# A change to a kernel

A Trainium2 kernel in raw Bass. Each change is traced through the code before it is run; then its result is given, and at the end why.

## The inputs

From the reference program:

~~~python
kernel_name = 'mk_sandwich_d1_jaxref_r8_712bd5'
~~~

The reference program's inputs, by name, type and shape:

~~~text
L0_attn_feature: float32 [4, 1024, 128]
L0_attn_wq_w: float32 [128, 128]
L0_attn_wq_b: float32 [128]
L0_attn_w2_w: float32 [128]
L0_attn_w2_b: float32 [1]
L0_attn_ln_g: float32 [128]
L0_attn_ln_b: float32 [128]
L0_ffn_Wq: float32 [128, 128]
L0_ffn_bq: float32 [128]
L0_ffn_Wk: float32 [128, 128]
L0_ffn_bk: float32 [128]
L0_ffn_Wv: float32 [128, 128]
L0_ffn_bv: float32 [128]
L0_ffn_Wo: float32 [128, 128]
L0_ffn_bo: float32 [128]
L0_ffn_Wg: float32 [128, 8]
L0_ffn_bg: float32 [8]
L0_ffn_W1: float32 [8, 128, 512]
L0_ffn_b1: float32 [8, 512]
L0_ffn_W2: float32 [8, 512, 128]
L0_ffn_b2: float32 [8, 128]
L0_ffn_g1: float32 [128]
L0_ffn_be1: float32 [128]
L0_ffn_g2: float32 [128]
L0_ffn_be2: float32 [128]
~~~

## The kernel

This version passes the check below. Parts that the changes do not touch are left out, as marked.

~~~python
from contextlib import ExitStack
import numpy as np
import concourse.bass as bass
from concourse import mybir
F32 = mybir.dt.float32
BF16 = mybir.dt.bfloat16
U32 = mybir.dt.uint32
ALU = mybir.AluOpType
ACT = mybir.ActivationFunctionType
AX = mybir.AxisListType
P = 128
B, T, D = 4, 1024, 128
WIN = 64
L = 32
NK = T // L
NC = NK - WIN // L
ROW = WIN + 1
H, HD = 16, 8
HP = H // 2
E, FF = 8, 512
FC = FF // P
QT = T // P
HALF = T // 2
VH = HD + 1
NT = 2 * QT + E - 1
GROUP = 4
NG = -(-NT // GROUP)
# ... lines 28 to 32 left out
def window_attention(nc, io, xt, w, stacks, s_weights, moe_dram):
    ctx = ExitStack()
    with ctx:
# ... lines 36 to 52 left out
        std = sb("std", [P, NK])
        rstd = sb("rstd", [P, NK])
# ... lines 55 to 83 left out
        s_pace, s_pace_act = sem("s_pace"), sem("s_pace_act")
# ... lines 85 to 98 left out
        def _(sp):
# ... lines 100 to 107 left out
            xs_dram, _ = moe_dram
# ... lines 109 to 117 left out
        def _(pool):
# ... lines 119 to 157 left out
        def _(act):
# ... lines 159 to 191 left out
        def _(dve):
# ... lines 193 to 279 left out
        def _(pe):
# ... lines 281 to 328 left out
def middle(nc, io, xt, x1_dram, h_dram):
    ctx = ExitStack()
    with ctx:
# ... lines 332 to 339 left out
        std, rstd, shift = sb("std2", [P, NK]), sb("rstd2", [P, NK]), sb("shift2", [P, NK])
# ... lines 341 to 347 left out
        def wide(t):
            return t[:, :].unsqueeze(1).broadcast_to((P, GK, D))
# ... lines 350 to 356 left out
        def _(sp):
# ... lines 358 to 373 left out
        def _(act):
# ... lines 375 to 388 left out
        def _(pool):
# ... lines 390 to 394 left out
        def _(dve):
            for n in range(3):
                def statistics(g):
                    if n == 0:
                        dve.wait_ge(m_tanh, g + 1)
                        nc.vector.scalar_tensor_tensor(y[:, ks(g), :], y[:, ks(g), :], 1.0, f[:, ks(g), :], ALU.add,
                                                       ALU.mult).then_inc(m_y, 1)
                        dve.wait_ge(m_y, g + 1)
                    elif n == 1:
                        dve.wait_ge(m_scaled, g + 1)
                        nc.vector.tensor_tensor(y[:, ks(g), :], y[:, ks(g), :], wide(b_row), ALU.add)\
                            .then_inc(m_affine, 1)
                        dve.wait_ge(m_affine, g + 1)
                    else:
                        dve.wait_ge(m_norm, NK + GK * (g + 1))
                        nc.vector.tensor_tensor(x[:, ks(g), :], x[:, ks(g), :], y[:, ks(g), :], ALU.add)\
                            .then_inc(m_res, 1)
                        dve.wait_ge(m_res, g + 1)
                    src = x if n == 2 else y
                    for k in range(GK * g, GK * g + GK):
                        nc.vector.bn_stats(stats[:, k, :], src[:, k, :]).then_inc(m_stats, 1)
                    for k in range(GK * g, GK * g + GK):
                        dve.wait_ge(m_stats, NK * n + k + 1)
                        nc.vector.bn_aggr(mv[:, k, :], stats[:, k, :]).then_inc(m_var, 1)
                def factors(g):
                    dve.wait_ge(m_std, G * n + g + 1)
                    nc.vector.reciprocal(rstd[:, ks(g)], std[:, ks(g)]).then_inc(m_rstd, 1)
                    dve.wait_ge(m_rstd, G * n + g + 1)
                    nc.vector.scalar_tensor_tensor(shift[:, ks(g)], mv[:, ks(g), 0], -1.0, rstd[:, ks(g)], ALU.mult,
                                                   ALU.mult).then_inc(m_shift, 1)
# ... lines 425 to 440 left out
def load_constants(sp, w, io, arrived):
    def row(n):
        return io[n].rearrange("(a d) -> a d", a=1)
    def halves(n):
# ... lines 445 to 462 left out
def bank_uses(x):
    if x[0] == "T":
        x = x[1:]
    if x[0] == "YS":
        return int(ends_group(x[1]))
    return 0 if x[0] == "Y" and x[2] % 4 != 3 else BANK_USES.get(x[0], 0)
def ends_group(j):
    return j % GROUP == GROUP - 1 or j == NT - 1
def in_group(g):
# ... lines 472 to 549 stand in the diff
    for u in range(HP * QT):
        hp, kt = divmod(u, QT)
# ... lines 552 to 613 stand in the diff
            + [("ST", g, 1) for g in range(4)] + in_turn(0, FIRST_READY) + [("MN", 0), ("MT", 0)])
ST_DMAS = 4
def uses(steps):
    return sum(bank_uses(x) for x in steps)
# ... lines 618 to 652 left out
NORMS = [(1, 0)] + [x for s in range(2, B + 1) for x in ((s, 0), (s - 1, 1), (s - 1, 2))] + [(B, 1), (B, 2)]
AFFINE = [x for x in NORMS if x[1] < 2]
def second_layer(nc, io, w, stacks, ident, eps, x1_dram, h_dram, parts_dram, moe_dram):
    ctx = ExitStack()
    with ctx:
# ... lines 658 to 669 left out
        rest = sb("rest", [P, HALF])
# ... lines 671 to 681 left out
        xr, xa2, acc = sb("xr", [P, QT, D]), sb("xa", [P, 2, QT, D]), sb("acc", [P, QT, D])
# ... lines 683 to 688 left out
        slot_f, slot_u = sb("slot_f", [P, 2, QT]), sb("slot_u", [P, 2, 2 * QT], U32)
# ... lines 690 to 692 left out
        yg = sb("yg", [P, 2, QT, D])
# ... lines 694 to 704 left out
        xs_dram, ys_dram = moe_dram
        xt = aot
        stats, mv = sb("stats3", [P, QT, 6]), sb("mv3", [P, QT, 2])
        std, rstd = sb("std3", [P, QT]), sb("rstd3", [P, QT])
# ... lines 709 to 716 left out
        s_pace, s_pace_act, s_pace_pool = sem("s_pace2"), sem("s_pace_act2"), sem("s_pace_pool")
# ... lines 718 to 729 left out
        s_weighed = sem("s_weighed")
        s_hr, s_hrb, s_xr = sem("s_hr"), sem("s_hrb"), sem("s_xr")
        l_stats, l_var, l_std, l_rstd, l_norm, l_scale, l_affine = (
            sem(n) for n in ("l_stats", "l_var", "l_std", "l_rstd", "l_norm", "l_scale", "l_affine"))
        s_gate, s_gexp, s_comb, s_sum, s_added, s_fin, s_out = (
            sem(n) for n in ("s_gate", "s_gexp", "s_comb", "s_sum", "s_added", "s_fin", "s_out"))
        s_sel, s_place, s_slots, s_experts, s_bias = (
            sem(n) for n in ("s_sel", "s_place", "s_slots", "s_experts", "s_bias"))
        s_sent, s_fetched, s_mixed = sem("s_sent"), sem("s_fetched"), sem("s_mixed")
        s_xs, s_ys = [sem(f"s_xs{i}") for i in range(2)], [sem(f"s_ys{i}") for i in range(2)]
        s_w1 = sem("s_w1")
        s_hs, s_gs = sem("s_hs"), sem("s_gs")
# ... lines 742 to 746 left out
        def wide(t, n=QT):
            return t[:, :].unsqueeze(1).broadcast_to((P, n, t.shape[1]))
# ... lines 749 to 751 left out
        def norm_index(s, k):
            return NORMS.index((s, k))
        def group_loads(s, g):
            return 16 * (NG // 2 * (s - 1) + g // 2 + 1)
        def half_of(t, s):
            return t[:, s % 2, :, :]
# ... lines 758 to 765 left out
        def taken(engine, fill):
            engine.wait_ge(free_of(fill), fill.turn() + 1)
        def split(engine, compute, k, t, s, fills):
# ... lines 769 to 772 left out
            for fill in fills:
                taken(engine, fill)
                engine.sem_inc(s_pace, 1)
            compute.tensor_tensor(full[:, :], rot[:, 0, :], rot[:, 1, :], ALU.add).then_inc(s_r, 1)
            engine.wait_ge(s_r, n + 1)
            engine.sem_inc(s_pace, 1)
            compute.tensor_copy(out[0], full[:, :]).then_inc(s_split, 1)
            engine.wait_ge(s_split, 3 * n + 1)
            compute.tensor_tensor(rest[:, :], full[:, :], out[0], ALU.subtract).then_inc(s_split, 1)
            engine.wait_ge(s_split, 3 * n + 2)
            engine.sem_inc(s_pace, 1)
            compute.tensor_copy(out[1], rest[:, :]).then_inc(s_split, 1)
            engine.wait_ge(s_split, 3 * n + 3)
            compute.tensor_tensor(out[2], rest[:, :], out[1], ALU.subtract).then_inc(s_sp, 1)
        @block.sync
        def _(sp):
            at = {}
            def wait(semaphore, n):
                sp.wait_ge(semaphore, n)
                sp.sem_inc(s_pace, 1)
            def step(x, s, fill):
# ... lines 794 to 800 left out
                elif name == "XR":
                    sp.dma_start(xr[:, :, :], x1_dram[s - 1].rearrange("(q p) d -> p q d", p=P)).then_inc(s_xr, 16)
                elif name == "PO":
                    wait(s_sp, 4 * (s + 1) + 2 * x[1] + 2)
                    if not starts:
                        for g in range(4):
                            wait(s_st[g], 16 * ST_DMAS * (s + 1))
# ... lines 808 to 810 left out
                elif name == "ST":
                    g, ahead = x[1], x[2]
                    nb = s + ahead
                    for k in range(2):
                        wait(s_po[k], 16 * PARTS * (nb + 1))
                    if not starts:
                        wait(s_pv, 64 * (nb - 1) + 16 * (g + 1))
# ... lines 818 to 823 left out
                elif name == "MT":
                    hp = x[1]
                    wait(free, fill.turn() + 1)
                    for k, rows in enumerate((m_hi, m_lo)):
                        for par in range(2):
                            r = 64 * par + M_ROW + k
# ... lines 830 to 836 stand in the diff
                    g = x[1]
                    n = len(in_group(g))
                    wait(s_sent, 16 * 2 * QT * s)
                    old = at.get(("XS", g - 2 if g >= 2 else NG - 2 + g))
                    if old:
                        wait(free_of(old), old.turn() + 1)
                    sp.dma_start(xs[:, g % 2, 0:n, :], xs_dram[GROUP * g:GROUP * g + n].rearrange("j p d -> p j d"))\
                        .then_inc(s_xs[g % 2], 16)
                elif name == "YS" and ends_group(x[1]):
                    g = x[1] // GROUP
                    n = len(in_group(g))
                    if g < 2:
                        wait(s_fetched, 16 * 2 * QT * (s - 1))
                    wait(free, fill.turn() + 1)
                    sp.dma_start(ys_dram[GROUP * g:GROUP * g + n].rearrange("j p d -> p j d"), ys[:, g % 2, 0:n, :])\
                        .then_inc(s_ys[g % 2], 16)
            passes(sp, step)
        @block.gpsimd
        def _(pool):
# ... lines 856 to 869 left out
            at = {}
            def step(x, s, fill):
# ... lines 872 to 875 left out
                elif name == "Y" and x[2] % 4 == 3:
                    half = x[2] // 4
                    taken(pool, at["B2", half])
                    pool.sem_inc(s_pace_pool, 1)
                    taken(pool, fill)
                    to = acc[:, 4 * half:4 * half + 4, :]
                    nc.gpsimd.tensor_tensor(to, to, part[:, half, :, :], ALU.add).then_inc(s_weighed, 1)
                elif name == "HR":
# ... lines 884 to 903 stand in the diff
                    pool.sem_inc(s_pace_pool, 1)
                    if g == 0:
                        taken(pool, at["B2", 1])
                        pool.sem_inc(s_pace_pool, 1)
                    else:
                        pool.wait_ge(s_hs, 2 * NG * (s - 1) + 2 * g)
                        pool.sem_inc(s_pace_pool, 1)
                    for j in in_group(g):
                        e = pool.value_load(expert_u[0:1, j:j + 1], min_val=0, max_val=E - 1)
# ... lines 913 to 929 stand in the diff
            at = {}
            def step(x, s, fill):
                name, b, starts, zeroth = x[0], *which(s)
                bank, free = bank_of(fill), free_of(fill)
                at[x] = fill
                if name == "PRE":
                    filled(act, fill)
                    nc.scalar.copy(cols[:, :], bank[:, 0:4 + E * FC]).then_inc(free, 1)
                elif name == "B":
                    hp, kt, t = x[1:]
                    if t == 0 and not (zeroth and hp == 0 and kt < 2):
                        act.wait_ge(s_pv, 64 * s + 8 * hp + kt - 1)
                        act.sem_inc(s_pace_act, 1)
                    act.wait_ge(s_s2, 128 * s + 16 * hp + 2 * kt + t + 1)
                    nc.scalar.activation(pt[:, kt % 2, :, tokens(t)], pair[fill.pair][:, :, :], ACT.Exp,
                                         scale=SCALE).then_inc(s_exp, 1)
                elif name == "HH":
                    e, f = x[1:]
                    if e < 2 and f == 0:
                        for i in range(2):
                            act.wait_ge(s_ys[i], group_loads(B - 1, NG - 2 + i))
                            act.sem_inc(s_pace_act, 1)
                    act.wait_ge(s_hid, FC * e + f + 1)
                    nc.scalar.activation(hid[:, e % 2, f, :], pair[fill.pair][:, :, :].rearrange("p t k -> p (t k)"),
                                         ACT.Gelu, bias=cols[:, 4 + FC * e + f:5 + FC * e + f]).then_inc(s_gelu, 1)
                elif name == "HS":
                    tiles = [j for j in (2 * x[1], 2 * x[1] + 1) if j < NT]
                    g = tiles[0] // GROUP
                    if x[1] % 2 == 0:
                        end = at.get(("YS", GROUP * (g - 1) - 1 if g >= 2 else
                                      (NT - 1 if g else NT - len(in_group(NG - 1)) - 1)))
                        if end:
                            taken(act, end)
                            act.sem_inc(s_pace_act, 1)
                    act.wait_ge(s_bias, s)
                    act.sem_inc(s_pace_act, 1)
                    act.wait_ge(s_hs, 2 * NG * (s - 1) + x[1] + 1)
# ... lines 967 to 971 left out
                elif name == "XS":
                    n = len(in_group(x[1]))
                    filled(act, fill)
                    nc.scalar.copy(xst[:, x[1] % 2, 0:n * P], bank[:, 0:n * P]).then_inc(free, 1)
                elif name in ("HT", "AT", "XT"):
                    filled(act, fill)
                    to = {"HT": ht, "AT": aot, "XT": xt}[name]
# ... lines 979 to 985 stand in the diff
                elif name == "B2":
                    filled(act, fill)
                    nc.scalar.copy(acc[:, 4 * x[1]:4 * x[1] + 4, :],
                                   bank[:, :].rearrange("p (q d) -> p q d", q=4)).then_inc(free, 1)
                elif name == "LND":
                    act.wait_ge(l_var, QT * (norm_index(s, x[1]) + 1))
                    nc.scalar.activation(std[:, :], mv[:, :, 1], ACT.Sqrt, bias=eps[:, :]).then_inc(l_std, 1)
                elif name == "GE":
# ... lines 994 to 997 left out
        def _(dve):
            nc.vector.memset(va[:, :, :, HD:], 1.0).then_inc(s_setup, 1)
            nc.vector.memset(p_o[:, :], 0.0).then_inc(s_setup, 1)
            for k, n in enumerate(("Wq", "Wk")):
                a = w[n][:, :].rearrange("p (h t e) -> p h t e", h=H, t=2)
# ... lines 1003 to 1020 stand in the diff
            at = {}
            def chain(s, ins):
# ... lines 1023 to 1028 stand in the diff
                name, b, starts, zeroth = x[0], *which(s)
                bank, free = bank_of(fill), free_of(fill)
                at[x] = fill
                xa = half_of(xa2, s)
                if name == "A":
# ... lines 1034 to 1052 left out
                elif name == "Y" and x[2] % 4 == 3:
                    e, half = x[1], x[2] // 4
                    filled(dve, fill)
                    if e:
                        dve.wait_ge(s_weighed, 2 * e + half - 1)
                    nc.vector.tensor_tensor(part[:, half, :, :], bank.rearrange("p (q d) -> p q d", q=4),
                                            comb[:, 4 * half:4 * half + 4, e:e + 1].broadcast_to((P, 4, D)),
                                            ALU.mult).then_inc(free, 1)
# ... lines 1061 to 1064 left out
                elif name == "OT":
# ... lines 1066 to 1069 left out
                    nc.vector.reciprocal(rcp[:, :, :], o[:, :, :, HD]).then_inc(s_rc, 1)
                    dve.wait_ge(s_rc, 2 * u + 1)
                    for half in range(2):
# ... lines 1073 to 1077 left out
                        ins.then_inc(free if half else s_rc, 1)
                elif name == "V":
                    t = x[1]
                    filled(dve, fill)
                    nc.vector.tensor_tensor(
                        va[:, 4 * t:4 * t + 4, :, 0:HD], bank[:, :].rearrange("p (q h e) -> p q h e", q=4, h=H),
                        w["bv"][:, :].rearrange("p (h e) -> p h e", h=H).unsqueeze(1).broadcast_to((P, 4, H, HD)),
                        ALU.add).then_inc(free, 1)
                elif name == "QK":
# ... lines 1087 to 1090 left out
                    nc.vector.scalar_tensor_tensor(rot[:, i, :], bank, cols[:, 2 * k + i:2 * k + i + 1],
                                                   w[("cos", "sin")[i]][:, tokens(t)], ALU.add,
                                                   ALU.mult).then_inc(free, 1)
                    if starts and i:
                        split(dve, nc.vector, k, t, s, [at[(*x[:3], 0)], fill])
                elif name == "WO":
                    t = x[1]
                    filled(dve, fill)
                    dve.wait_ge(s_hrb, s)
                    if s > 2:
                        dve.wait_ge(s_out, 16 * (s - 2))
# ... lines 1102 to 1148 stand in the diff
                                            bank[:, 0:4 * E].rearrange("p (q e) -> p q e", q=4),
                                            wide(w["bg"], 4), ALU.add).then_inc(free, 1)
                elif name == "GA":
                    for t in range(2):
                        taken(dve, at["GL", t])
                    chain(s, nc.vector.reduce_max(mx[:, :], logit[:, :, :], AX.X))
                    chain(s, nc.vector.tensor_tensor(logit[:, :, :], logit[:, :, :], per_tile(mx[:, :]), ALU.subtract))
                elif name == "GB":
# ... lines 1157 to 1160 left out
                    dve.sem_inc(s_pace, 1)
                    for q in range(QT):
                        nc.vector.max(top[:, q, :], prob[:, q, :]).then_inc(s_sum, 1)
                elif name == "GC":
                    for q in range(QT):
                        dve.wait_ge(s_sum, 16 * (s - 1) + q + 1)
                        dve.sem_inc(s_pace, 1)
# ... lines 1168 to 1172 left out
                    for k in range(2):
                        nc.vector.tensor_tensor(pick[:, k, :, :], wide(expert), per_tile(idx_f[:, :, k]),
                                                ALU.is_equal).then_inc(s_comb, 1)
                        nc.vector.tensor_tensor(wk[:, s % 2, k, :], top[:, :, k], mx[:, :], ALU.mult).then_inc(s_comb, 1)
                    dve.wait_ge(s_comb, 7 * (s - 1) + 4)
                    nc.vector.tensor_tensor(sel[:, :, :], pick[:, 0, :, :], pick[:, 1, :, :], ALU.add).then_inc(s_sel, 1)
                    for k in range(2):
                        nc.vector.tensor_tensor(pw[:, k, :, :], pick[:, k, :, :], per_tile(wk[:, s % 2, k, :]),
                                                ALU.mult).then_inc(s_comb, 1)
                    dve.wait_ge(s_comb, 7 * (s - 1) + 6)
# ... lines 1183 to 1192 stand in the diff
                    then(nc.vector.reduce_sum(tiles_of[:, :], cmp8[:, :, :], AX.X))
                    then(nc.vector.tensor_tensor(cmp8[:, :, :], wide(tiles_of, E), lower[:, :, :], ALU.mult))
                    then(nc.vector.reduce_sum(upto[:, :], cmp8[:, :, :], AX.X))
                    then(nc.vector.tensor_tensor(base[:, :], upto[:, :], tiles_of[:, :], ALU.subtract))
                    nc.vector.scalar_tensor_tensor(place[:, :, :], wide(base), float(P),
                                                   bank[:, 0:QT * E].rearrange("p (q e) -> p q e", q=QT), ALU.mult,
                                                   ALU.add).then_inc(free, 1)
                    taken(dve, fill)
                    for k in range(2):
                        ins = nc.vector.tensor_tensor(placed[:, k, :, :], pick[:, k, :, :], place[:, :, :], ALU.mult)
                        if k:
                            then(ins)
# ... lines 1205 to 1210 stand in the diff
                    then(nc.vector.reduce_sum(row_f[:, :], before_t[:, :, :], AX.X))
                    then(nc.vector.tensor_scalar(expert_t[:, :], row_f[:, :], float(E - 1), None, ALU.min))
                    nc.vector.tensor_copy(expert_u[:, :], expert_t[:, :]).then_inc(s_experts, 1)
                    if s > 1:
                        for i in range(2):
                            dve.wait_ge(s_ys[i], group_loads(s - 1, NG - 2 + i))
                            dve.sem_inc(s_pace, 1)
                    then(nc.vector.tensor_tensor(before_t[:, :, :], expert_t[:, :].unsqueeze(2).broadcast_to((P, NT, E)), tiled,
                                                 ALU.is_equal))
                    then(nc.vector.tensor_tensor(bias_e[:, :, :, :], before_t[:, :, :].unsqueeze(2).broadcast_to((P, NT, FC, E)),
                                                 cols[:, 4:4 + E * FC].rearrange("p (e f) -> p f e", f=FC).unsqueeze(1)
                                                 .broadcast_to((P, NT, FC, E)), ALU.mult))
                    nc.vector.reduce_sum(bias_t[:, :, :], bias_e[:, :, :, :], AX.X).then_inc(s_bias, 1)
                elif name == "YS" and ends_group(x[1]):
                    g = x[1] // GROUP
                    n = len(in_group(g))
                    if s > 1 or g >= 2:
                        dve.wait_ge(s_ys[g % 2], group_loads(s, g) - 16)
                        dve.sem_inc(s_pace, 1)
# ... lines 1230 to 1236 stand in the diff
        def _(pe):
            at, chosen = {}, {}
            def emptied(s, fill):
                if fill.prior:
                    kind, i = fill.prior
                    pe.wait_ge({"A": s_max, "B": s_exp, "HH": s_gelu, "HS": s_gs}[kind], i + 1)
            def weigh_values(s, hp, kt):
                pe.wait_ge(s_exp, 128 * s + 16 * hp + 2 * kt + 2)
# ... lines 1245 to 1252 left out
            def step(x, s, fill):
# ... lines 1254 to 1265 left out
                elif name == "A":
                    hp, q, t = x[1:]
                    if q == 0 and t == 0 and hp % 2 == 0:
                        pe.wait_ge(s_st[hp % HP // 2], 16 * ST_DMAS * (b + 1 + hp // HP))
# ... lines 1270 to 1275 left out
                elif name == "B":
                    hp, kt, t = x[1:]
# ... lines 1278 to 1309 left out
                elif name == "Y":
                    e, q = x[1], x[2]
                    if q == 0:
                        pe.wait_ge(s_gelu, FC * (e + 1))
# ... lines 1314 to 1329 left out
                elif name == "XS":
                    g = x[1]
                    pe.wait_ge(s_xs[g % 2], group_loads(s, g))
# ... lines 1333 to 1335 left out
                elif name == "HS":
# ... lines 1337 to 1350 left out
                    ins.then_inc(s_hs, 1)
                elif name == "YS":
                    j = x[1]
                    pe.wait_ge(s_gs, 2 * NG * (s - 1) + j // 2 + 1)
                    for f in range(FC):
                        ins = nc.tensor.matmul(bank[:, tile(j % GROUP)], hs[:, j // GROUP % 2, f, tile(j % GROUP)],
                                               w["W2"][:, bass.ds(chosen[j], 1), f, :].rearrange("p e d -> p (e d)"), start=f == 0, stop=f == FC - 1)
                    if ends_group(j):
                        ins.then_inc(full_bank, 1)
                elif name in ("HT", "AT", "XT"):
# ... lines 1361 to 1367 stand in the diff
                    for q in range(4):
                        ins = nc.tensor.transpose(bank[:, tile(q)], src[:, 4 * x[1] + q, :], ident[:, :])
                    ins.then_inc(full_bank, 1)
                elif name == "QK":
                    k, t, i = x[1:]
                    taken(pe, at["HT", t])
# ... lines 1374 to 1404 left out
def program(nc, io):
# ... lines 1406 to 1408 left out
    moe_dram = (nc.dram_tensor("xs_dram", (NT, P, D), F32).ap(), nc.dram_tensor("ys_dram", (NT, P, D), F32).ap())
# ... lines 1410 to 1445 left out
~~~

## The check

Each version is built for the chip and then run in the instruction-level simulator with its race detector on. The run must end, and the outputs must be finite and agree with the reference within bounds. A version can fail by a data race, a semaphore race, a deadlock, NaN or inf, wrong values, a read of memory that it has not written, or a refusal by the build. The simulator fills memory that was never written with NaN and refuses most reads of bytes that still belong to an earlier tile.

## Change 1, to the kernel above

~~~diff
--- before.py
+++ after.py
@@ -472,78 +472,109 @@
     return range(GROUP * g, min(GROUP * g + GROUP, NT))
 def turned(k):
     return [("QK", k, t, i) for t in range(2) for i in range(2)]
-AHEAD = {(0, 1): [("HQ",)], (0, 3): [("HT", 0)], (0, 4): [("HT", 1)], (2, 4): turned(0)[:2], (2, 7): turned(0)[2:],
-         (3, 1): turned(1)[:2], (3, 4): turned(1)[2:], (3, 6): [("PO", 0), ("PO", 1)], (4, 3): [("ST", 0, 1)],
-         (4, 6): [("ST", 1, 1)], (6, 3): [("ST", 2, 1)]}
-AFTER = {(0, 1): [("AT", 0), ("AT", 1)], (0, 2): [("WO", 0), ("WO", 1), ("LNS", 0)], (0, 5): [("LND", 0), ("LNN", 0)],
-         (0, 6): [("XT", 0), ("XT", 1)], (0, 7): [("GL", 0), ("GL", 1), ("GA",)], (1, 0): [("GE",), ("GB",)],
-         (1, 1): [("GC",), ("RK",), ("SC",)], (1, 6): [("CT", 0), ("CT", 1), ("B2", 0), ("B2", 1)],
-         (7, 2): [("YG",)]}
-TAIL = {(1, 0): [("XR",)], (1, 3): [("ADD",)], (1, 5): [("LNS", 1)], (1, 7): [("LND", 1), ("LNN", 1), ("LNS", 2)],
-        (2, 2): [("LND", 2), ("LNN", 2), ("OUT",)]}
-GROUP_AT = (23, 29, 35, 41, 47, 53)
-FIRST_READY, READY = 1, 2
+def halves_of(name, k):
+    return [(name, k, h) for h in range(2)]
+AHEAD = {1: [("HQ",)], 3: [("HT", 0)], 4: [("HT", 1)], 20: turned(0)[:2], 23: turned(0)[2:], 26: turned(1)[:2],
+         29: turned(1)[2:], 31: [("PO", 0), ("PO", 1)], 35: [("ST", 0, 1)], 38: [("ST", 1, 1)], 51: [("ST", 2, 1)]}
+AFTER = {0: [("AT", 0), ("AT", 1)], 1: [("WO", 0)], 2: [("LNS", 0, 0), ("WO", 1), ("LNS", 0, 1)],
+         4: [("LND", 0)], 5: [("LNN", 0, 0)], 6: [("LNN", 0, 1), ("XT", 0)], 7: [("XT", 1), ("GL", 0), ("GL", 1)],
+         9: [("GA",), ("GE",)], 10: [("GB",)], 11: [("GC",)], 13: [("RK",)], 14: [("RT",)],
+         15: [("SC", 0), ("SC", 1)], 16: [("SC", 2), ("SC", 3)], 17: [("SC", 4), ("SC", 5), ("CT", 0)],
+         18: [("SC", 6), ("SC", 7), ("CT", 1)], 19: [("B2", 0), ("B2", 1)]}
+TAIL = {**{u: [("YG", u)] for u in range(QT)}, 8: [("XR",)], 12: [("ADD", 0)], 13: [("ADD", 1)], 14: [("LNS", 1, 0)],
+        15: [("LNS", 1, 1)], 16: [("LND", 1)], 17: [("LNN", 1, 0)], 18: [("LNN", 1, 1)], 19: [("LNS", 2, 0)],
+        20: [("LNS", 2, 1)], 21: [("LND", 2)], 22: [("LNN", 2, 0)], 23: [("LNN", 2, 1), ("OUT",)]}
+GROUP_AT = (26, 32, 38, 44, 50, 56)
+FIRST_READY, READY = 1, 3
+VECTOR_TIME = {"LNS": 1.6, "LNN": 2.6, "ADD": 3.4, "GB": 1.6, "GC": 3.0, "RK": 2.0, "RT": 2.6, "OC": 0.7, "OT": 0.9,
+               "V": 0.9, "QK": 0.75, "WO": 0.7, "MT": 0.6, "YS": 0.66, "MN": 0.1, "GA": 0.5, "GL": 0.2}
 def in_turn(first, end):
     return [("A", hp, q, t) for hp in range(first, end) for q in range(QT) for t in range(2)]
 def order(s):
     attn, moe, last = s < B, s > 0, s == B - 1
     if not attn:
+        for steps in TAIL.values():
+            for x in steps:
+                if x[0] in ("YG", "XR"):
+                    yield "T", *x
         yield "PV", -1, QT - 1
         yield "OC", -1
         yield "OT", -1
-        for name in ("AT", "WO"):
-            for t in range(2):
-                yield name, t
-        for name in ("LNS", "LND", "LNN"):
-            yield name, 0
-        for name in ("XT", "GL"):
-            for t in range(2):
-                yield name, t
+        for t in range(2):
+            yield "AT", t
+        for t in range(2):
+            yield "WO", t
+            yield "LNS", 0, t
+        yield "LND", 0
+        for t in range(2):
+            yield "LNN", 0, t
+            yield "XT", t
+        yield "GL", 0
+        yield "GL", 1
         yield "GA",
         yield "GE",
         for f in range(FC):
             yield "HH", 0, f
         yield "GB",
         yield "GC",
+        for f in range(FC):
+            yield "HH", 1, f
+        for h in range(2):
+            yield "T", "ADD", h
         for name in ("CT", "B2"):
             for t in range(2):
-                if (name, t) == ("CT", 0):
-                    for steps in TAIL.values():
-                        for x in steps:
-                            yield "T", *x
-                    yield "XR",
                 yield name, t
+        rest = [halves_of("LNS", 1), [("LND", 1), *halves_of("LNN", 1)], halves_of("LNS", 2),
+                [("LND", 2), *halves_of("LNN", 2), ("OUT",)]]
         for e in range(E):
             for f in range(FC):
-                if e + 1 < E:
+                if 0 < e < E - 1:
                     yield "HH", e + 1, f
                 yield "Y", e, 2 * f
                 yield "Y", e, 2 * f + 1
-        yield "ADD",
+            if e % 2 == 0:
+                for x in rest[e // 2]:
+                    yield "T", *x
+        for h in range(2):
+            yield "ADD", h
         for k in (1, 2):
-            for name in ("LNS", "LND", "LNN"):
-                yield name, k
+            for h in range(2):
+                yield "LNS", k, h
+            yield "LND", k
+            for h in range(2):
+                yield "LNN", k, h
         yield "OUT",
         return
     if moe:
         yield "ST", 3, 0
     halves = in_turn(READY if moe else FIRST_READY, HP if last else HP + READY)
+    total = len(halves)
     stream, waiting, due = [], [], []
-    def maxima(n):
-        for _ in range(n):
-            if not halves:
-                return
+    busy = [0.0]
+    def spent(x):
+        busy[0] += VECTOR_TIME.get(x[1] if x[0] == "T" else x[0], 0.0)
+        return x
+    def maxima(u, force=0):
+        least = 2 * u - 10 if moe else 5 * u // 2 + 1
+        n = 0
+        while halves and n < 1 + (not moe) and (n < force or total - len(halves) < least or busy[0] <= 0.9):
             x = halves.pop(0)
+            busy[0] += 1.25
+            n += 1
             yield x
             if x[2:] == (QT - 1, 1):
-                yield "MN", x[1]
+                yield spent(("MN", x[1]))
                 waiting.append(("MT", x[1]))
-    def grouped():
-        return stream and stream[0][1] % GROUP
     def small():
-        while due and not grouped():
+        heavy = 0
+        while due:
+            name = due[0][1] if due[0][0] == "T" else due[0][0]
+            if name in ("LNS", "LNN", "ADD", "GB", "GC", "RT"):
+                if heavy:
+                    return
+                heavy = 1
             x = due.pop(0)
-            yield x
+            yield spent(x)
             if bank_uses(x):
                 return
     passed = []
@@ -552,62 +583,70 @@
         due += waiting
         waiting.clear()
         phase = moe and u in GROUP_AT
+        busy[0] = max(0.0, busy[0] - 1.9)
+        yield "B", hp, kt, 0
+        yield from maxima(u)
         if phase:
             g = GROUP_AT.index(u)
-            assert not stream and ("XS", g) in passed
-            for n, i in enumerate(range(2 * g, 2 * g + 2)):
-                yield "HS", i
-                yield from maxima(1)
-                if n == 0:
-                    yield "PV", *divmod(u - 1, QT)
-                    if kt == 0:
-                        yield "OC", hp - 1
-                    yield from maxima(1)
+            assert ("XS", g) in passed
+            yield "HS", 2 * g
+            yield from maxima(u, 1)
+            yield ("PV", *divmod(u - 1, QT))
+            if kt == 0:
+                yield spent(("OC", hp - 1))
+            for n in range(2):
+                if stream:
+                    yield stream.pop(0)
+            yield from maxima(u, 1)
+            yield "HS", 2 * g + 1
+            yield from maxima(u, 1)
+            while stream:
+                yield spent(stream.pop(0))
+            busy[0] = max(0.0, busy[0] - 5.0)
             stream += [("YS", j) for j in in_group(g)]
             due += [("XL", g + 2)] * (g + 2 < NG)
-        def experts(n):
-            for _ in range(n):
-                if stream and (grouped() or not due):
-                    yield stream.pop(0)
-        yield "B", hp, kt, 0
-        yield from maxima(1 if moe else 1 + (u < 2 * QT))
-        for x in small():
-            passed.append(x)
-            yield x
-        yield from experts(0 if phase else 1)
+        else:
+            for x in small():
+                passed.append(x)
+                yield x
+        busy[0] = max(0.0, busy[0] - 1.9)
         yield "B", hp, kt, 1
-        yield from maxima(u % 4 != 0 if moe else 1)
+        yield from maxima(u)
         if u and not phase:
             yield ("PV", *divmod(u - 1, QT))
         elif moe and not u:
             yield "PV", -1, QT - 1
         if u == 0:
-            yield "V", 0
-            yield "V", 1
+            yield spent(("V", 0))
+            yield spent(("V", 1))
         if kt == 0 and (hp or moe) and not phase:
-            yield "OC", hp - 1
+            yield spent(("OC", hp - 1))
+        if moe and u > GROUP_AT[-1] + 1 and stream:
+            while stream:
+                yield spent(stream.pop(0))
         for x in small():
             passed.append(x)
             yield x
-        yield from experts(1 if phase else int(len(stream) > 2))
         if kt == 0 and (hp or moe):
             due.append(("OT", hp - 1))
         if not last:
-            due += AHEAD.get((hp, kt), [])
-        if (hp, kt) == (5, 2):
+            due += AHEAD.get(u, [])
+        if u == 42:
             due.append(("HR",))
         if moe:
-            due += AFTER.get((hp, kt), [])
-            if u == GROUP_AT[0] - 5:
+            due += AFTER.get(u, [])
+            if u == GROUP_AT[0] - 6:
                 due += [("XL", 0), ("XL", 1)]
             if u + 5 in GROUP_AT:
                 due.insert(0, ("WC", GROUP_AT.index(u + 5)))
             if u + 3 in GROUP_AT:
                 due.insert(0, ("XS", GROUP_AT.index(u + 3)))
             if s > 1:
-                due += [("T", *x) for x in TAIL.get((hp, kt), [])]
+                due += [("T", *x) for x in TAIL.get(u, [])]
     assert not stream
-    yield from maxima(len(halves))
+    while halves:
+        busy[0] = 0.0
+        yield from maxima(HP * QT)
     due += waiting
     yield from due
 PROLOGUE = ([("PRE",), ("HQ",), ("HT", 0), ("HT", 1)] + turned(0) + [("PO", 0)] + turned(1) + [("PO", 1)]
@@ -830,7 +869,7 @@
                             sp.dma_start(qs[r:r + 1, hp % HP, :].rearrange("a (q p) -> a q p", p=P),
                                          rows[QT * par:QT * par + QT, hp % 2, :]).then_inc(s_mr[hp % 2], 16)
                 elif name == "OUT":
-                    wait(s_fin, s)
+                    wait(s_fin, 2 * s)
                     sp.dma_start(io["out"][s - 1].rearrange("(q p) d -> p q d", p=P), half_of(xa2, s)).then_inc(s_out, 16)
                     wait(s_out, 16 * s)
                 elif name == "XL":
@@ -884,20 +923,21 @@
                     pool.wait_ge(s_hr, 16 * (s + 1))
                     nc.gpsimd.tensor_tensor(hr[:, :, :], hr[:, :, :], wide(w["bo"]), ALU.add).then_inc(s_hrb, 1)
                 elif name == "SC":
-                    pool.wait_ge(l_affine, AFFINE.index((s, 0)) + 1)
-                    pool.sem_inc(s_pace_pool, 1)
-                    if s > 1:
-                        for i in range(2):
-                            pool.wait_ge(s_xs[i], group_loads(s - 1, NG - 2 + i))
-                            pool.sem_inc(s_pace_pool, 1)
-                    pool.wait_ge(s_slots, s)
-                    for q in range(QT):
-                        for k in range(2):
-                            i = QT * k + q
-                            nc.gpsimd.indirect_dma_start(
-                                xs_dram.rearrange("j p d -> (j p) d"),
-                                bass.IndirectOffsetOnAxis(slot_u[:, s % 2, i:i + 1], 0),
-                                half_of(xa2, s)[:, q, :], None).then_inc(s_sent, 16)
+                    q = x[1]
+                    if q == 0:
+                        pool.wait_ge(l_affine, 2 * AFFINE.index((s, 0)) + 2)
+                        pool.sem_inc(s_pace_pool, 1)
+                        if s > 1:
+                            for i in range(2):
+                                pool.wait_ge(s_xs[i], group_loads(s - 1, NG - 2 + i))
+                                pool.sem_inc(s_pace_pool, 1)
+                        pool.wait_ge(s_slots, s)
+                    for k in range(2):
+                        i = QT * k + q
+                        nc.gpsimd.indirect_dma_start(
+                            xs_dram.rearrange("j p d -> (j p) d"),
+                            bass.IndirectOffsetOnAxis(slot_u[:, s % 2, i:i + 1], 0),
+                            half_of(xa2, s)[:, q, :], None).then_inc(s_sent, 16)
                 elif name == "WC":
                     g = x[1]
                     pool.wait_ge(s_experts, s)
@@ -913,17 +953,20 @@
                         nc.gpsimd.tensor_copy(w1[:, j % GROUP, :], w["W1"][:, bass.ds(e, 1), :].rearrange("p e i -> p (e i)"))\
                             .then_inc(s_w1, 1)
                 elif name == "YG":
-                    pool.wait_ge(s_added, s - 1)
-                    pool.sem_inc(s_pace_pool, 1)
-                    for i in range(2):
-                        pool.wait_ge(s_ys[i], group_loads(s, NG - 2 + i))
+                    q = x[1]
+                    if q == 0:
+                        pool.wait_ge(s_added, 2 * (s - 1))
                         pool.sem_inc(s_pace_pool, 1)
+                        pool.wait_ge(s_hs, 2 * NG * s)
+                        pool.sem_inc(s_pace_pool, 1)
+                        for i in range(2):
+                            pool.wait_ge(s_ys[i], group_loads(s, NG - 2 + i))
+                            pool.sem_inc(s_pace_pool, 1)
                     for k in range(2):
-                        for q in range(QT):
-                            i = QT * k + q
-                            nc.gpsimd.indirect_dma_start(
-                                yg[:, k, q, :], None, ys_dram.rearrange("j p d -> (j p) d"),
-                                bass.IndirectOffsetOnAxis(slot_u[:, s % 2, i:i + 1], 0)).then_inc(s_fetched, 16)
+                        i = QT * k + q
+                        nc.gpsimd.indirect_dma_start(
+                            yg[:, k, q, :], None, ys_dram.rearrange("j p d -> (j p) d"),
+                            bass.IndirectOffsetOnAxis(slot_u[:, s % 2, i:i + 1], 0)).then_inc(s_fetched, 16)
             passes(pool, step)
         @block.scalar
         def _(act):
@@ -979,7 +1022,7 @@
                     nc.scalar.copy(to[:, tokens(x[1])], bank[:, :]).then_inc(free, 1)
                 elif name == "CT":
                     if s > 1:
-                        act.wait_ge(s_added, s - 1)
+                        act.wait_ge(s_added, 2 * (s - 1))
                         act.sem_inc(s_pace_act, 1)
                     filled(act, fill)
                     nc.scalar.copy(ct[:, tokens(x[1])], bank[0:E, :]).then_inc(free, 1)
@@ -1003,18 +1046,20 @@
                 b = wp[:, k, :].rearrange("p (h t e) -> p h t e", h=H, t=2)
                 for t in range(2):
                     nc.vector.tensor_copy(b[:, :, t, :], a[:, :, 1 - t, :]).then_inc(s_setup, 1)
-            def statistics(n, xa):
-                for q in range(QT):
+            def statistics(n, xa, h):
+                quads = range(4 * h, 4 * h + 4)
+                for q in quads:
                     nc.vector.bn_stats(stats[:, q, :], xa[:, q, :]).then_inc(l_stats, 1)
-                for q in range(QT):
+                for q in quads:
                     dve.wait_ge(l_stats, QT * n + q + 1)
                     dve.sem_inc(s_pace, 1)
                     nc.vector.bn_aggr(mv[:, q, :], stats[:, q, :]).then_inc(l_var, 1)
-            def normed(n, xa):
-                dve.wait_ge(l_std, n + 1)
-                nc.vector.reciprocal(rstd[:, :], std[:, :]).then_inc(l_rstd, 1)
-                dve.wait_ge(l_rstd, n + 1)
-                for q in range(QT):
+            def normed(n, xa, h):
+                if h == 0:
+                    dve.wait_ge(l_std, n + 1)
+                    nc.vector.reciprocal(rstd[:, :], std[:, :]).then_inc(l_rstd, 1)
+                    dve.wait_ge(l_rstd, n + 1)
+                for q in range(4 * h, 4 * h + 4):
                     nc.vector.tensor_scalar(xa[:, q, :], xa[:, q, :], mv[:, q, 0:1], rstd[:, q:q + 1], ALU.subtract,
                                             ALU.mult).then_inc(l_norm, 1)
             link = [0]
@@ -1023,6 +1068,11 @@
                 link[0] = link[0] % 8 + 1
                 ins.then_inc(s_gate, 1)
                 dve.wait_ge(s_gate, 8 * (s - 1) + link[0])
+            placings = [0]
+            def then(ins):
+                placings[0] += 1
+                ins.then_inc(s_place, 1)
+                dve.wait_ge(s_place, placings[0])
             def per_tile(t):
                 return t.unsqueeze(2).broadcast_to((P, QT, E))
             def step(x, s, fill):
@@ -1102,47 +1152,52 @@
                     nc.vector.tensor_tensor(xa[:, 4 * t:4 * t + 4, :], bank[:, :].rearrange("p (q d) -> p q d", q=4),
                                             hr[:, 4 * t:4 * t + 4, :], ALU.add).then_inc(free, 1)
                 elif name == "LNS":
-                    k = x[1]
+                    k, h = x[1:]
                     if k == 0:
-                        for t in range(2):
-                            taken(dve, at["WO", t])
+                        taken(dve, at["WO", h])
                     elif k == 1:
-                        dve.wait_ge(s_added, s)
+                        dve.wait_ge(s_added, 2 * (s - 1) + h + 1)
                     else:
-                        dve.wait_ge(l_affine, AFFINE.index((s, 1)) + 1)
-                    statistics(norm_index(s, k), xa)
+                        dve.wait_ge(l_affine, 2 * AFFINE.index((s, 1)) + h + 1)
+                    statistics(norm_index(s, k), xa, h)
                 elif name == "LNN":
-                    k = x[1]
+                    k, h = x[1:]
                     n = norm_index(s, k)
-                    normed(n, xa)
+                    normed(n, xa, h)
+                    half = xa[:, 4 * h:4 * h + 4, :]
+                    dve.wait_ge(l_norm, QT * n + 4 * h + 4)
                     if k == 2:
+                        dve.sem_inc(s_pace, 1)
                         dve.wait_ge(s_xr, 16 * s)
-                        dve.wait_ge(l_norm, QT * (n + 1))
-                        nc.vector.tensor_tensor(xa[:, :, :], xa[:, :, :], xr[:, :, :], ALU.add).then_inc(s_fin, 1)
+                        nc.vector.tensor_tensor(half, half, xr[:, 4 * h:4 * h + 4, :], ALU.add).then_inc(s_fin, 1)
                     else:
                         gain, bias = ((w["g1"], w["be1"]), (w["g2"], w["be2"]))[k]
-                        dve.wait_ge(l_norm, QT * (n + 1))
-                        nc.vector.tensor_tensor(xa[:, :, :], xa[:, :, :], wide(gain), ALU.mult).then_inc(l_scale, 1)
-                        dve.wait_ge(l_scale, AFFINE.index((s, k)) + 1)
-                        nc.vector.tensor_tensor(xa[:, :, :], xa[:, :, :], wide(bias), ALU.add).then_inc(l_affine, 1)
+                        nc.vector.tensor_tensor(half, half, wide(gain, 4), ALU.mult).then_inc(l_scale, 1)
+                        dve.wait_ge(l_scale, 2 * AFFINE.index((s, k)) + h + 1)
+                        nc.vector.tensor_tensor(half, half, wide(bias, 4), ALU.add).then_inc(l_affine, 1)
                 elif name == "ADD" and s < B:
+                    h = x[1]
+                    half = xa[:, 4 * h:4 * h + 4, :]
                     taken(dve, at["B2", 1])
                     dve.sem_inc(s_pace, 1)
                     dve.wait_ge(s_fetched, 16 * 2 * QT * s)
-                    nc.vector.tensor_tensor(xa[:, :, :], xa[:, :, :], acc[:, :, :], ALU.add).then_inc(s_mixed, 1)
-                    dve.wait_ge(s_mixed, (QT + 1) * (s - 1) + 1)
+                    nc.vector.tensor_tensor(half, half, acc[:, 4 * h:4 * h + 4, :], ALU.add).then_inc(s_mixed, 1)
+                    mixed = (QT + 2) * (s - 1) + 5 * h
+                    dve.wait_ge(s_mixed, mixed + 1)
                     for k in range(2):
-                        for q in range(QT):
+                        for q in range(4 * h, 4 * h + 4):
                             if k:
-                                dve.wait_ge(s_mixed, (QT + 1) * (s - 1) + q + 2)
+                                dve.wait_ge(s_mixed, mixed + 2 + q - 4 * h)
                             ins = nc.vector.scalar_tensor_tensor(xa[:, q, :], yg[:, k, q, :], wk[:, s % 2, k, q:q + 1],
                                                                  xa[:, q, :], ALU.mult, ALU.add)
                             if not k:
                                 ins.then_inc(s_mixed, 1)
                     ins.then_inc(s_added, 1)
                 elif name == "ADD":
-                    dve.wait_ge(s_weighed, 2 * E)
-                    nc.vector.tensor_tensor(xa[:, :, :], xa[:, :, :], acc[:, :, :], ALU.add).then_inc(s_added, 1)
+                    h = x[1]
+                    half = xa[:, 4 * h:4 * h + 4, :]
+                    dve.wait_ge(s_weighed, 2 * E - 1 + h)
+                    nc.vector.tensor_tensor(half, half, acc[:, 4 * h:4 * h + 4, :], ALU.add).then_inc(s_added, 1)
                 elif name == "GL":
                     filled(dve, fill)
                     nc.vector.tensor_tensor(logit[:, 4 * x[1]:4 * x[1] + 4, :],
@@ -1183,10 +1238,6 @@
                     nc.vector.tensor_tensor(comb[:, :, :], pw[:, 0, :, :], pw[:, 1, :, :], ALU.add)\
                         .then_inc(s_comb, 1)
                 elif name == "RK":
-                    def then(ins):
-                        placings[0] += 1
-                        ins.then_inc(s_place, 1)
-                        dve.wait_ge(s_place, placings[0])
                     filled(dve, fill)
                     then(nc.vector.tensor_tensor(cmp8[:, :, :], bank[:, QT * E:QT * E + E].unsqueeze(2).broadcast_to((P, E, QT)),
                                                  steps8[:, :].unsqueeze(1).broadcast_to((P, E, QT)), ALU.is_gt))
@@ -1205,6 +1256,7 @@
                     then(nc.vector.reduce_sum(slot_f[:, :, :], placed[:, :, :, :], AX.X))
                     nc.vector.tensor_copy(slot_u[:, s % 2, :].rearrange("p (k q) -> p k q", k=2), slot_f[:, :, :])\
                         .then_inc(s_slots, 1)
+                elif name == "RT":
                     tiled = expert[:, :].unsqueeze(1).broadcast_to((P, NT, E))
                     then(nc.vector.tensor_tensor(before_t[:, :, :], wide(upto, NT),
                                                  tiles_at[:, :].unsqueeze(2).broadcast_to((P, NT, E)), ALU.is_le))
@@ -1230,7 +1282,6 @@
                     filled(dve, fill)
                     nc.vector.tensor_copy(ys[:, g % 2, 0:n, :], bank[:, 0:n * P].rearrange("p (j d) -> p j d", j=n))\
                         .then_inc(free, 1)
-            placings = [0]
             dve.wait_ge(s_iota, 8)
             passes(dve, step)
         @block.tensor
@@ -1361,7 +1412,7 @@
                     if name == "HT":
                         pe.wait_ge(s_hq, 16 * (s + 2))
                     if name == "XT":
-                        pe.wait_ge(l_affine, AFFINE.index((s, 0)) + 1)
+                        pe.wait_ge(l_affine, 2 * AFFINE.index((s, 0)) + x[1] + 1)
                     if x == ("AT", 0):
                         taken(pe, at["OT", -1])
                     src = {"HT": hq, "AT": ao, "XT": half_of(xa2, s)}[name]
~~~

### Trace

1. Hunks in order.
 - Schedule tables: AHEAD, AFTER and TAIL are now keyed by u. LNS, LNN and ADD split into halves, SC and YG split per q, and RT is split from RK. READY goes 2 to 3. GROUP_AT moves.
 - `order`: the `not attn` pass is rewritten. `maxima`, `small` and the phase code are now driven by a `busy` estimate.
 - SP OUT: the s_fin target becomes 2*s.
 - Pool: SC is per q. YG is per q, with a new s_hs wait.
 - ACT CT: the s_added target becomes 2*(s-1).
 - DVE: `statistics` and `normed` take a half; `then`/`placings` move up; LNS, LNN and ADD work by halves; RT becomes its own branch.
 - PE XT: the l_affine target is per half.

2. Constants. NT = 2*8+8-1 = 23 and NG = 6, so 2*NG = 12 HS steps per pass. HP*QT = 64 values of u, and B = 4. Moe passes with attention are s = 1, 2, 3; pass s = 4 takes `if not attn`. A "T" step serves the preceding batch: TAIL is emitted only for `s > 1`, and XR reads `x1_dram[s - 1]`.

3. Do the half-size statistics keep their counts? For n, half 0 adds 4 to l_stats with waits QT*n+1..4; half 1 adds 4 with waits QT*n+5..8. LND waits `l_var, QT * (norm_index(s, x[1]) + 1)`, which is both halves. `normed` takes the reciprocal only at h=0, after `l_std, n + 1`. Half 1 follows on DVE, after the same l_rstd wait. l_norm's target QT*n+4h+4 is 4, then 8. The next norm's bn_aggr into mv stands behind this on the same engine, and LND's read of mv precedes `l_std`. The counts hold.

4. Does the order of norms match NORMS, which places (s,0) before (s-1,1)? In moe passes `due` is first-in first-out except for the front inserts of WC and XS. LNN 0 is appended at u=5 and 6, T LNS 1 at u=14. In the last pass LNN 0 precedes the T steps in `rest`, and (4,1) and (4,2) come at the end. The sequence matches.

5. l_scale and l_affine targets `2 * AFFINE.index((s, k)) + h + 1`: for (1,0) they are 1 and 2, for (2,0) 3 and 4, for (1,1) 5 and 6. PE's XT uses x[1] as the half, reading tiles 4*x[1]+q, the same half. SC waits for +2, both halves. Matched.

6. s_mixed in ADD: per half 1 + 4 increments, 10 per batch, against `(QT + 2) * (s - 1) + 5 * h`. For s=1, h=1, base 5: the add gives 6, and k=0 gives 7..10. For q=4 the k=1 wait is 5+2+0 = 7, and for q=7 it is 10. Right. s_added rises by 2 per batch: LNS 1 waits 2(s-1)+h+1, and CT and YG wait 2(s-1). Right.

7. Last-batch ADD: s_weighed gets one increment per (e, half), 16 in all. Half 0 waits 15, the increment after acc half 0 of e=7; half 1 waits 16. Right.

8. YG's new wait `s_hs, 2 * NG * s`: for batch 1 in pass 2 it needs 12, the total at the end of pass 1. Those HS steps precede pass 2 on PE, so it can be met. The s_ys waits are group_loads(s, 4) = group_loads(s, 5) = 48*s, unchanged.

9. Can T ADD read acc after B2 has overwritten it? T ADD is queued at u=12 and 13, B2 at u=19. ACT's CT waits s_added at 2(s-1) and precedes B2 on ACT's strict FIFO queue. Closed by that wait.

10. RK and RT: `then` now sits outside both branches with one `placings` counter, so RT's waits continue RK's count. RT reads `upto`, written in RK under a `then` wait. RT redefines nothing that RK alone held except `tiled`, which it assigns itself. Closed.

11. Does each batch still get its XR load? Consumer: `dve.wait_ge(s_xr, 16 * s)` in LNN with k == 2, for s = 1..4, so targets 16, 32, 48 and 64. Producer: `sp.dma_start(xr...).then_inc(s_xr, 16)`, once per XR step.
 - Before: TAIL's `("XR",)` as a T step in passes 2, 3 and 4 serves batches 1, 2 and 3. The removed `yield "XR",` before CT in the `not attn` pass serves batch 4. Four loads, 64.
 - After: passes 2 and 3 take XR from TAIL key 8. Pass 4 takes it from the opening loop, `if x[0] in ("YG", "XR"): yield "T", *x`, which serves batch 3. That makes 48.

12. Is a plain XR yielded elsewhere in the new `not attn` branch? Read to its `return`: PV, OC, OT, AT, WO, LNS, LND, LNN, XT, GL, GA, GE, HH, GB, GC, more HH, T ADD, CT, B2. Then come HH and Y with `rest` (T LNS, T LND, T LNN, T OUT), then ADD, LNS, LND, LNN and OUT. There is none. AHEAD and AFTER have none, and neither does PROLOGUE. The body of `passes` is left out, but it is unchanged, and the earlier yields already account for exactly 64.

13. Follow it to the end. In pass 4, `yield "LNN", 2, h` runs with s = 4. After l_norm, DVE waits for s_xr >= 64, and SP has issued only three loads. Each load adds 16, since a DMA increments its semaphore by 16 on completion, as the Trainium skill states. The value stops at 48. SP itself then goes to OUT, `wait(s_fin, 2 * s)` = 8, with s_fin at 6. DVE waits on s_xr and SP waits on DVE; no printed line adds to s_xr.

14. Remaining places. The last YS group: `stream` holds three entries after u=56 and empties at u=58, so `assert not stream` holds. In `maxima`, `least` = 2u-10 gives 36 by u=23, while heads through 3 need 16 by u=24; the lead is enough. XS is inserted at the front of `due` three u's before its phase, so it is passed in time.

15. Weighing. The half-size counts and waits all balance. The certain fault is the dropped batch-4 XR: on every schedule DVE waits for 64 on a semaphore that ends at 48. Earlier passes show no fault in the printed lines, so the forecast is a hang in the last pass.

Verdict before the run: it deadlocks (chance of passing: 4 in 100).

### Result

The version deadlocked.

~~~text
DeadlockException: Deadlock detected!
simulate(): machine quiescent with 10 timeline(s) still parked — deadlock:
  Core 0: DVE is stuck at I-28991 (TensorTensor, kernel.py:1172): s_xr (Sem199) is 48 and must be >= 64. Everything found on this core that adds to it has run; SP I-22138 (DMACopy, kernel.py:841) is the last in program order.
  Core 0: ACT is stuck at I-37790 (EventSemaphore, just after kernel.py:1035): barrier_Pool_Activation_PE_DVE_SP_release (Sem97) is 0 and must be >= 1. PL I-37799 (EventSemaphore) would add 4, but comes 1 instruction after I-37798, where PL is stuck.
  Core 0: PE is stuck at I-37792 (EventSemaphore, just after kernel.py:1366): barrier_Pool_Activation_PE_DVE_SP_release (Sem97) is 0 and must be >= 1. PL I-37799 (EventSemaphore) would add 4, but comes 1 instruction after I-37798, where PL is stuck.
  Core 0: PL is stuck at I-37798 (EventSemaphore, just after kernel.py:921): barrier_Pool_Activation_PE_DVE_SP_gather (Sem96) is 2 and must be >= 4. DVE I-37793 (Drain, just after kernel.py:1172) would add 1, but comes 8 instructions after I-28991, where DVE is stuck; 1 more
~~~

## Trying a fix

Steps 11 to 13 found this. DVE I-28991's `s_xr` is 48 and must reach 64; SP I-22138, its last adder, is the third load. The repair supplies batch 4's `XR` after `T OUT`, whose SP wait for `s_fin` 6 protects the single `xr`.

~~~diff
--- before.py
+++ after.py
@@ -536,4 +536,5 @@
                 for x in rest[e // 2]:
                     yield "T", *x
+        yield "XR",
         for h in range(2):
             yield "ADD", h
~~~

The fourth load brings `s_xr` to 64. It is issued after batch 3's `T OUT`, so after both reads of `xr` for that batch, and its increments come after the wait for 48. ACT, PE and PL already stood at the closing barrier, so no second missing count shows there. What remains unproved is batch 4's last half-size normalisation, its output and any wrong values that the deadlock kept from being compared. Chance of passing: 88 in 100.

The patched version passed the check.

The run confirms that the fourth load cures the deadlock, and that the rest of the change passes with it; the patched version was not run on a chip. Nothing of the change is given up, and no order is added beyond what the single `xr` needs. The step could also stand later, before the `LNN` with k == 2, but not before batch 3's last T step.

## Why change 1 failed

The rule comes from the code: `dve.wait_ge(s_xr, 16 * s)` needs one XR load per batch. Before the change, the plain `yield "XR",` that stood before CT supplied the load for batch 4, and the T steps yielded just ahead of it kept it behind batch 3's `OUT`.

A chip would be harmed too, by the code's own count: the wait can never be met, and the Trainium skill lists unsatisfiable semaphore waits as a cause of hangs. That is not run.

The trace in hindsight. Steps 11 to 13 decided it: the loads were counted against the `16 * s` target pass by pass, the last one included.

Step 13 has a false phrase, "no printed line adds to s_xr". The XR line adds 16 and does so three times; the true fact is that no printed line yields a fourth load. Step 1 also overstates `busy`: only `maxima` tests it, while `small` stops on `heavy` or a bank use, and the phase code only changes it.

Steps 2 and 11 take a T step as the preceding batch while `passes` is left out; the count in the message fits that. The patched version keeps the same half-size counts, so its pass supports them in the simulator.

To carry over. When a schedule's steps are regrouped or a generator branch is rewritten, add up for each semaphore the increments of the producing steps still yielded across all passes, the last one included, and compare the sum with the largest target that its consumer waits for.
